# A change to a kernel

A Trainium2 kernel in raw Bass. Each change is traced through the code before it is run; then its result is given, and at the end why.

## The inputs

The reference program's inputs, by name, type and shape:

~~~text
x: float32 [6250, 256]
src: int32 [100000]
dst: int32 [100000]
edge_attr_64: float32 [100000, 64]
edge_type_6: int32 [100000]
edge_weight: float32 [100000]
node_type_3: int32 [6250]
L0_gnn_ln_g: float32 [256]
L0_gnn_ln_b: float32 [256]
L0_gnn_Wq: float32 [256, 256]
L0_gnn_bq: float32 [256]
L0_gnn_Wk: float32 [256, 256]
L0_gnn_bk: float32 [256]
L0_gnn_Wv: float32 [256, 256]
L0_gnn_bv: float32 [256]
L0_gnn_Wo: float32 [256, 256]
L0_gnn_bo: float32 [256]
L0_gnn_Wdk: float32 [256, 64]
L0_gnn_bdk: float32 [256]
L0_gnn_Wdv: float32 [256, 64]
L0_gnn_bdv: float32 [256]
L1_gnn_Wk: float32 [3, 256, 256]
L1_gnn_bk: float32 [3, 256]
L1_gnn_Wq: float32 [3, 256, 256]
L1_gnn_bq: float32 [3, 256]
L1_gnn_Wv: float32 [3, 256, 256]
L1_gnn_bv: float32 [3, 256]
L1_gnn_Wa: float32 [3, 256, 256]
L1_gnn_ba: float32 [3, 256]
L1_gnn_rel_pri: float32 [6, 4]
L1_gnn_rel_att: float32 [6, 4, 64, 64]
L1_gnn_rel_msg: float32 [6, 4, 64, 64]
L1_gnn_skip: float32 [3]
L1_gnn_ln_g: float32 [3, 256]
L1_gnn_ln_b: float32 [3, 256]
~~~

## The kernel

This version passes the check below. Parts that the changes do not touch are left out, as marked.

~~~python
from contextlib import ExitStack
import numpy as np
import concourse.bass as bass
from concourse import mybir
F32 = mybir.dt.float32
F32R = mybir.dt.float32r
BF16 = mybir.dt.bfloat16
I32 = mybir.dt.int32
ALU = mybir.AluOpType
ACT = mybir.ActivationFunctionType
AX = mybir.AxisListType.X
ds = bass.ds
P = 128
N, E, D, R = 6250, 100000, 256, 64
TYPES, RELS, HEADS = 3, 6, 4
DK = D // HEADS
HALF = D // P
# ... lines 18 to 43 left out
class Item:
    def __init__(self, i, off, unroll):
        self.i, self.off, self.unroll = i, off, unroll
    def slot(self, depth):
        return self.off % depth
    def prev(self, n=1):
        return Item(self.i, self.off - n, self.unroll)
# ... lines 51 to 59 left out
def wait(eng, sem, item, lag=0, per=1, extra=0):
    value = item.count(lag, per, extra)
    if not (isinstance(value, int) and value <= 0):
        eng.wait_ge(sem, value)
# ... lines 64 to 132 left out
        before = nc.snapshot_sems()
# ... lines 134 to 139 left out
        c.update(w1=w1, w1_loaded=w1_loaded)
# ... lines 141 to 147 left out
        c.update(w2=w2, w2_loaded=w2_loaded)
        edges_1(nc, c)
        nodes_out(nc, c)
def prepare(nc, c):
# ... lines 152 to 154 left out
    with ExitStack() as ctx:
# ... lines 156 to 218 left out
        with nc.Block() as block:
# ... lines 220 to 283 left out
            def _(dve):
# ... lines 285 to 376 left out
                for j in range(0, GROUPS, LANE_STEP):
                    some = slice(j, j + LANE_STEP)
# ... lines 379 to 396 left out
                link(dve.tensor_tensor(len_f[:], hi_f[:], lo_f, ALU.subtract))
# ... lines 398 to 401 left out
                link(dve.tensor_tensor(hi0_f[:], hi0_f[:], lo0_f[:], ALU.subtract))
# ... lines 403 to 418 left out
def nodes_0(nc, c):
# ... lines 420 to 422 left out
    with ExitStack() as ctx:
        def sb(name, shape, dt=F32):
            return ctx.enter_context(nc.sbuf_tensor(name, shape, dt))
        def ps(name, shape):
            return ctx.enter_context(nc.psum_tensor(name, shape, F32))
# ... lines 428 to 444 left out
        xnT_p = [ps(f"xnT_p{k}", [P, HALF, GROUP]) for k in range(2)]
        q_p = [ps(f"q_p{k}", [GROUP, D]) for k in range(2)]
        kv_p = [ps(f"kv_p{k}", [GROUP, 2 * D]) for k in range(2)]
# ... lines 448 to 456 left out
        qkv_summed, q_ready, kv_ready = sem("qkv0_summed"), sem("q0_ready"), sem("kv0_ready")
# ... lines 458 to 460 left out
        with nc.Block() as block:
# ... lines 462 to 494 left out
            def _(pool):
# ... lines 496 to 504 left out
                def last_part(it):
                    k = it.slot(4)
                    wait(pool, q_first, it)
                    pool.tensor_tensor(q_parts[k][0:GROUP, D:2 * D].bitcast(F32R), q[k][:], q_parts[k][0:GROUP, 0:D],
                                       ALU.subtract).then_inc(q_last, 1)
                run_stages(pool, GROUPS, ((2, residual), (7, last_part)), UN)
            @block.scalar
            def _(act):
# ... lines 513 to 541 left out
                def first_part(it):
                    k = it.slot(4)
                    wait(act, q_ready, it)
                    if not (isinstance(it.i, int) and it.index < UN):
                        act.wait_ge(q_stored[k], it.round(0) * 16)
                    act.copy(q_parts[k][0:GROUP, 0:D].bitcast(F32R), q[k][:]).then_inc(q_first, 1)
# ... lines 548 to 550 left out
            def _(dve):
# ... lines 552 to 592 left out
                def bias_q(it):
# ... lines 594 to 596 left out
                    dve.tensor_tensor(q[k][:], q_p[k % 2][:], b_qkv[0:GROUP, 0:D], ALU.add).then_inc(q_ready, 1)
# ... lines 598 to 611 left out
            def _(pe):
# ... lines 613 to 621 left out
                def project(it):
                    k = it.slot(4)
                    wait(pe, xnT_ready, it, per=HALF)
                    wait(pe, q_ready, it, 2)
                    wait(pe, kv_ready, it, 2)
                    for j in range(HALF):
                        pe.matmul(q_p[k % 2][:], xnT[k][:, j, :], w_qkv[:, j, 0:D], start=j == 0, stop=j == HALF - 1)
# ... lines 629 to 633 left out
def edges_0(nc, c):
    sem, sems = c["sem"], c["sems"]
    w0 = c["w0"]
    with ExitStack() as ctx:
        def sb(name, shape, dt=F32):
            return ctx.enter_context(nc.sbuf_tensor(name, shape, dt))
        def ps(name, shape, dt=F32):
            return ctx.enter_context(nc.psum_tensor(name, shape, dt))
# ... lines 642 to 667 left out
        gates_p = [ps(f"gates_p{t}", [P, 2 * D]) for t in range(T0)]
        qe_p = ps("qe_p", [P, T0, D])
        hotT_p = ps("hotT_p", [GROUP, T0, P], BF16)
        sum_p = ps("sum_p", [GROUP, 2, D])
# ... lines 672 to 685 left out
        with nc.Block() as block:
            @block.sync
            def _(sp):
# ... lines 689 to 699 left out
                def load(it):
# ... lines 701 to 730 left out
                    sp.reg_alu(done, 1, done, ALU.subtract)
# ... lines 732 to 762 left out
            def _(act):
                steps = chunk_steps(act, c["steps0"])
                def split_lead(it):
# ... lines 766 to 768 left out
                    act.copy(lead[k][:], feat[s][:]).then_inc(lead_ready, 1)
                def hot_out(it):
# ... lines 771 to 773 left out
                    act.copy(hotT[k][:], hotT_p[:]).then_inc(hotT_ready, 1)
# ... lines 775 to 801 left out
            def _(dve):
# ... lines 803 to 814 left out
                dve.tensor_tensor(w_rest[:], w_raw[:], w_lead[:], ALU.subtract).then_inc(w_ready, 1)
                for h in range(2):
                    row = slice(h * R + BIAS_REST, h * R + BIAS_REST + 1)
                    dve.tensor_tensor(b_rows[row, :], b_raw[row, :], b_lead[row, :], ALU.subtract).then_inc(w_ready, 1)
                steps = chunk_steps(dve, c["steps0"])
                def one_hot(it):
# ... lines 821 to 827 left out
                def same_block(it):
                    s = it.slot(U)
                    last = s if isinstance(it.i, int) and it.index == 0 else it.prev().slot(U)
# ... lines 831 to 838 left out
                def split_rest(it):
# ... lines 840 to 842 left out
                    dve.tensor_tensor(rest[k][:], feat[s][:], lead[k][:], ALU.subtract).then_inc(rest_ready, 1)
# ... lines 844 to 853 left out
                def add_total(it):
# ... lines 855 to 859 left out
                    dve.scalar_tensor_tensor(total[s][:], total[it.prev().slot(U)][:], keep[s][:],
# ... lines 861 to 876 left out
                run_chunks(dve, steps, ((2, q_times_k), (2, messages), (2, scores), (0, one_hot), (0, same_block),
                                        (0, split_rest), (2, weights), (3, add_total)))
            @block.tensor
            def _(pe):
                pe.wait_ge(w_ready, 3)
                steps = chunk_steps(pe, c["steps0"])
                def turn(it):
                    wait(pe, hot_ready, it)
                    wait(pe, hotT_ready, it, 1)
                    for t in range(T0):
                        ins = pe.transpose(hotT_p[:, t, :], hot[it.slot(4)][:, t, :], ident16[:])
                    ins.then_inc(hotT_turned, 1)
                def edge_gates(it):
                    k = it.slot(2)
                    wait(pe, rest_ready, it)
                    for pair in range(PAIR):
                        for at in (2 * pair, 2 * pair + 1):
                            if not (isinstance(it.i, int) and it.index == 0):
                                pe.wait_ge(gates_ready, it.count(2, T0, at + 1))
                        tiles = [(TILE_ORDER[2 * pair + h], slice(h * R, (h + 1) * R)) for h in range(2)]
                        for t, rows in tiles:
                            pe.matmul(gates_p[t][:], ones_r[rows, :], b_rows[rows, :], start=True, stop=False)
                        for t, rows in tiles:
                            pe.matmul(gates_p[t][:], lead[k][rows, pair, :], w_lead[rows, :], start=False, stop=False)
                        for t, rows in tiles:
                            pe.matmul(gates_p[t][:], lead[k][rows, pair, :], w_rest[rows, :], start=False, stop=False)
                        for t, rows in tiles:
                            pe.matmul(gates_p[t][:], rest[k][rows, pair, :], w_lead[rows, :],
                                      start=False, stop=True).then_inc(gates_summed, 1)
                def q_of_edges(it):
                    k, s = it.slot(2), it.slot(U)
                    wait(pe, hotT_ready, it)
                    wait(pe, qk_ready, it, 1)
                    for t in range(T0):
                        for j in range(2):
                            ins = pe.matmul(qe_p[:, t, :], hotT[k][:, t, :],
                                            q_blk[s][0:GROUP, j * D:(j + 1) * D].bitcast(F32R),
                                            start=j == 0, stop=j == 1)
                    ins.then_inc(qe_ready, 1)
                def sum_messages(it):
                    k = it.slot(2)
                    wait(pe, hot_w_ready, it)
                    wait(pe, msg_ready, it)
                    wait(pe, total_ready, it, 1)
                    for t in range(T0):
                        ins = pe.matmul(sum_p[:, k, :], hot_w[k][:, t, :], msg[k][:, t, :],
                                        start=t == 0, stop=t == T0 - 1)
                    ins.then_inc(msg_summed, 1)
                run_chunks(pe, steps, ((1, edge_gates), (3, sum_messages), (1, q_of_edges), (0, turn)))
def nodes_1(nc, c):
    sem, sems = c["sem"], c["sems"]
    w0 = c["w0"]
    UN = 4
    KINDS = TYPES * HALF
    with ExitStack() as ctx:
        def sb(name, shape, dt=F32):
            return ctx.enter_context(nc.sbuf_tensor(name, shape, dt))
        def ps(name, shape):
            return ctx.enter_context(nc.psum_tensor(name, shape, F32))
        w_o, w_raw, a_raw, prior, bias = (c["w1"][name] for name in ("w_o", "w_kvq1", "a_rel", "prior", "b_kvq1"))
        w_lead, w_rest = sb("w1_lead", [P, KINDS, 3 * D], F32R), sb("w1_rest", [P, KINDS, 3 * D], F32R)
        a_lead, a_rest = sb("a_lead", [P, HALF, RELS, P], F32R), sb("a_rest", [P, HALF, RELS, P], F32R)
        who_in = [sb(f"who_in{k}", [P, 2], I32) for k in range(UN)]
        who_out = [sb(f"who_out{k}", [P, 2], I32) for k in range(UN)]
        agg_xh = [sb(f"agg_xh{k}", [P, 2 * D]) for k in range(UN)]
        aggT = [sb(f"aggT{k}", [P, HALF, P]) for k in range(2)]
        x1h1 = [sb(f"x1h1_{k}", [P, 2 * D]) for k in range(UN)]
        x1, h1 = [t[:, 0:D] for t in x1h1], [t[:, D:2 * D] for t in x1h1]
        stat = [sb(f"stat_h1_{k}", [P, 6]) for k in range(UN)]
        mv = [sb(f"mv_h1_{k}", [P, 2]) for k in range(UN)]
        std = [sb(f"std_h1_{k}", [P, 1]) for k in range(UN)]
        rstd = [sb(f"rstd_h1_{k}", [P, 1]) for k in range(UN)]
        shift = [sb(f"shift_h1_{k}", [P, 1]) for k in range(UN)]
        hT_lead = [sb(f"hT_lead{k}", [P, HALF, P], F32R) for k in range(2)]
        hT_rest = [sb(f"hT_rest{k}", [P, HALF, P], F32R) for k in range(2)]
        kv = [sb(f"kv1{k}", [P, 2 * D]) for k in range(UN)]
        q = [sb(f"q1{k}", [P, D]) for k in range(2)]
        qT_lead = [sb(f"qT_lead{k}", [P, HALF, P], F32R) for k in range(2)]
# ... lines 955 to 967 stand in the diff
        aggT_turned, aggT_ready, out_summed = sem("aggT_turned"), sem("aggT_ready"), sem("out_summed")
        x1_ready, stat_ready, mean_ready, std_ready = sem("x1_ready"), sem("stat1"), sem("mean1"), sem("std1")
        rstd_ready, shift_ready, h1_ready = sem("rstd1"), sem("shift1"), sem("h1_ready")
        hT_turned, hT_lead_ready, hT_split = sem("hT_turned"), sem("hT_lead"), sem("hT_split")
        kv_summed, kv_ready, q_summed, q_ready = sem("kv1_summed"), sem("kv1_ready"), sem("q1_summed"), sem("q1_ready")
        qT_turned, qT_lead_ready, qT_split = sem("qT_turned"), sem("qT_lead"), sem("qT_split")
        rel_summed, rel_act, rel_dve = sem("rel_summed"), sem("rel_act"), sem("rel_dve")
        x_stored, kv_stored, rel_stored = sems("x1_stored", UN), sems("kv1_stored", UN), sems("qrel_stored", 2)
        held = sem("node1_held")
        qrel_rows = c["qrel_d"].rearrange("(n r) d -> n (r d)", r=RELS)
        def of_head(k, h):
            return qrel[k][:].rearrange("n (r h e) -> n r h e", r=RELS, h=HEADS)[:, :, h, :]
        def rounds(eng, sem_list, it, depth, per=16):
            if not (isinstance(it.i, int) and it.index < depth):
                if depth == UN:
                    eng.wait_ge(sem_list[it.slot(UN)], it.round(0) * per)
                else:
                    wait_pair(eng, sem_list, it)
        with nc.Block() as block:
            @block.sync
            def _(sp):
                def load_in(it):
                    k = it.slot(UN)
                    rows = ds(it.index * P, P)
                    rounds(sp, gathered, it, UN)
                    sp.sem_inc(held, 1)
                    sp.dma_start(who_in[k][:], c["who_d"][rows, :]).then_inc(who_in_loaded[k], 16)
                def load_out(it):
                    k = it.slot(UN)
                    rows = ds(it.index * P, P)
                    rounds(sp, kv_stored, it, UN)
                    sp.sem_inc(held, 1)
                    if not (isinstance(it.i, int) and it.index < UN):
                        wait_pair(sp, rel_stored, it.prev(2))
                        sp.sem_inc(held, 1)
                    sp.dma_start(who_out[k][:], c["who_d"][rows, :]).then_inc(who_out_loaded[k], 16)
                def store_x(it):
                    k = it.slot(UN)
                    rows = ds(it.index * P, P)
                    wait(sp, h1_ready, it)
                    sp.sem_inc(held, 1)
                    sp.dma_start(c["x1h1_d"][rows, :], x1h1[k][:]).then_inc(x_stored[k], 16)
                run_stages(sp, BATCHES, ((0, load_in), (5, store_x), (4, load_out)), UN)
                for k in range(UN):
                    sp.wait_ge(x_stored[k], 16 * len(range(k, BATCHES, UN)))
                    sp.wait_ge(kv_stored[k], 16 * len(range(k, BATCHES, UN)))
                for k in range(2):
                    sp.wait_ge(rel_stored[k], 16 * len(range(k, BATCHES, 2)))
            @block.gpsimd
            def _(pool):
                def gather(it):
                    k = it.slot(UN)
                    wait_slot(pool, who_in_loaded, it)
                    pool.sem_inc(held, 1)
                    wait(pool, x1_ready, it, UN)
                    pool.sem_inc(held, 1)
                    pool.indirect_dma_start(agg_xh[k][:], None, c["agg_xh_d"][0:NP, :],
                                            bass.IndirectOffsetOnAxis(ap=who_in[k][:, 0:1], axis=0)
                                            ).then_inc(gathered[k], 16)
                def scatter_kv(it):
                    k = it.slot(UN)
                    wait_slot(pool, who_out_loaded, it)
                    pool.sem_inc(held, 1)
                    wait(pool, kv_ready, it)
                    pool.sem_inc(held, 1)
                    pool.indirect_dma_start(c["kv1_d"], bass.IndirectOffsetOnAxis(ap=who_out[k][:, 1:2], axis=0),
                                            kv[k][:], None, bounds_check=NP - 1, oob_is_err=False
                                            ).then_inc(kv_stored[k], 16)
                def scatter_rel(it):
                    k = it.slot(2)
                    wait(pool, rel_act, it)
                    pool.sem_inc(held, 1)
                    wait(pool, rel_dve, it)
                    pool.sem_inc(held, 1)
                    pool.indirect_dma_start(qrel_rows, bass.IndirectOffsetOnAxis(ap=who_out[it.slot(UN)][:, 1:2], axis=0),
                                            qrel[k][:], None, bounds_check=NP - 1, oob_is_err=False
                                            ).then_inc(rel_stored[k], 16)
                run_stages(pool, BATCHES, ((0, gather), (6, scatter_kv), (7, scatter_rel)), UN)
            @block.scalar
            def _(act):
                act.copy(w_lead[:], w_raw[:]).then_inc(w_lead_ready, 1)
                act.wait_ge(scaled, RELS * HALF)
                act.copy(a_lead[:], a_raw[:]).then_inc(w_lead_ready, 1)
                def agg_out(it):
                    k = it.slot(2)
                    wait(act, aggT_turned, it)
                    wait(act, out_summed, it, 2)
                    act.copy(aggT[k][:], aggT_p).then_inc(aggT_ready, 1)
                def root(it):
                    k = it.slot(UN)
                    wait(act, mean_ready, it)
                    wait(act, shift_ready, it, UN)
                    act.activation(std[k][:], mv[k][:, 1:2], ACT.Sqrt, bias=c["eps"][:]).then_inc(std_ready, 1)
                def relu(it):
                    k = it.slot(UN)
                    wait(act, shift_ready, it)
                    rounds(act, x_stored, it, UN)
                    wait(act, hT_turned, it, UN)
                    act.activation(h1[k], x1[k], ACT.Relu, bias=shift[k][:], scale=rstd[k][:]).then_inc(h1_ready, 1)
# ... lines 1067 to 1074 stand in the diff
                    wait(act, rel_summed, it, 2, per=HEADS)
                    act.copy(qT_lead[k][:], qT_p).then_inc(qT_lead_ready, 1)
                def rel_out(it):
                    k = it.slot(2)
                    wait(act, rel_summed, it, per=HEADS)
                    rounds(act, rel_stored, it, 2)
                    for h in range(ON_ACT):
                        ins = act.copy(of_head(k, h), rel_p[h][:])
                    ins.then_inc(rel_act, 1)
                run_stages(act, BATCHES, ((3, relu), (4, h_lead), (6, q_lead), (2, root), (1, agg_out), (7, rel_out)), UN)
            @block.vector
            def _(dve):
                for r in range(RELS):
                    for a in range(HALF):
                        dve.tensor_scalar(a_raw[:, a, r, :], a_raw[:, a, r, :], prior[:, a, r:r + 1], DK ** -0.5,
                                          ALU.mult, ALU.mult).then_inc(scaled, 1)
                dve.wait_ge(w_lead_ready, 1)
                dve.tensor_tensor(w_rest[:], w_raw[:], w_lead[:], ALU.subtract).then_inc(w_ready, 1)
                dve.wait_ge(scaled, RELS * HALF)
                dve.wait_ge(w_lead_ready, 2)
                dve.tensor_tensor(a_rest[:], a_raw[:], a_lead[:], ALU.subtract).then_inc(w_ready, 1)
                kind = dve.alloc_register("bias_kind")
                def residual(it):
                    k = it.slot(UN)
                    wait(dve, out_summed, it)
                    rounds(dve, x_stored, it, UN)
                    dve.tensor_tensor(x1[k], agg_p[:, 1, :], agg_xh[k][:, D:2 * D], ALU.add).then_inc(x1_ready, 1)
                    wait(dve, x1_ready, it)
                    dve.bn_stats(stat[k][:], x1[k]).then_inc(stat_ready, 1)
                    wait(dve, stat_ready, it)
                    dve.sem_inc(held, 1)
                    wait(dve, shift_ready, it, UN)
                    dve.sem_inc(held, 1)
                    dve.bn_aggr(mv[k][:], stat[k][:]).then_inc(mean_ready, 1)
                def scale(it):
                    k = it.slot(UN)
                    wait(dve, std_ready, it)
                    wait(dve, h1_ready, it, UN)
                    dve.reciprocal(rstd[k][:], std[k][:]).then_inc(rstd_ready, 1)
                    wait(dve, rstd_ready, it)
                    dve.scalar_tensor_tensor(shift[k][:], mv[k][:, 0:1], -1.0, rstd[k][:],
                                             ALU.mult, ALU.mult).then_inc(shift_ready, 1)
# ... lines 1117 to 1124 stand in the diff
                    t = dve.snap(kind, min_val=0, max_val=TYPES - 1)
                    wait(dve, kv_summed, it)
                    dve.sem_inc(held, 1)
                    rounds(dve, kv_stored, it, UN)
                    dve.sem_inc(held, 1)
                    dve.tensor_tensor(kv[k][:], kv_p[:], bias[:, ds(t, 1), 0:2 * D].rearrange("p o n -> p (o n)"),
                                      ALU.add).then_inc(kv_ready, 1)
                    wait(dve, q_summed, it)
# ... lines 1133 to 1139 stand in the diff
                    k = it.slot(2)
                    wait(dve, qT_lead_ready, it)
                    wait(dve, rel_summed, it, 2, per=HEADS)
                    dve.tensor_tensor(qT_rest[k][:], qT_p, qT_lead[k][:], ALU.subtract).then_inc(qT_split, 1)
                def rel_out(it):
                    k = it.slot(2)
                    wait(dve, rel_summed, it, per=HEADS)
                    rounds(dve, rel_stored, it, 2)
                    for h in range(ON_ACT, HEADS):
                        ins = dve.tensor_copy(of_head(k, h), rel_p[h][:])
                    ins.then_inc(rel_dve, 1)
                run_stages(dve, BATCHES, ((3, scale), (2, residual), (4, h_rest), (6, q_rest), (5, kvq_out),
                                          (7, rel_out)), UN)
            @block.tensor
            def _(pe):
                kind = pe.alloc_register("weight_kind")
                def turn_agg(it):
                    k = it.slot(UN)
                    wait_slot(pe, gathered, it)
                    wait(pe, x1_ready, it, 1)
                    for j in range(HALF):
                        ins = pe.transpose(aggT_p[:, j, :], agg_xh[k][:, j * P:(j + 1) * P], c["ident"][:])
                    ins.then_inc(aggT_turned, 1)
                def out_project(it):
                    k = it.slot(2)
                    wait(pe, aggT_ready, it)
                    for j in range(HALF):
                        ins = pe.matmul(agg_p[:, 1, :], aggT[k][:, j, :], w_o[:, j, :],
                                        start=j == 0, stop=j == HALF - 1)
                    ins.then_inc(out_summed, 1)
                def turn_h(it):
# ... lines 1171 to 1176 stand in the diff
                def project(it):
                    k = it.slot(2)
                    pe.reg_load(kind, c["type_of"][0:1, ds(it.index, 1)])
                    t = pe.snap(kind, min_val=0, max_val=TYPES - 1)
                    wait(pe, hT_split, it)
                    if isinstance(it.i, int) and it.index == 0:
                        pe.wait_ge(w_ready, 2)
                    def sum_parts(dst, cols):
                        for a in range(HALF):
                            lead, rest = hT_lead[k][:, a, :], hT_rest[k][:, a, :]
                            row = ds(t * HALF + a, 1)
                            pe.matmul(dst, lead, w_lead[:, row, cols], start=a == 0, stop=False)
                            pe.matmul(dst, lead, w_rest[:, row, cols], start=False, stop=False)
                            ins = pe.matmul(dst, rest, w_lead[:, row, cols], start=False, stop=a == HALF - 1)
# ... lines 1191 to 1200 stand in the diff
                def relate(it):
                    k = it.slot(2)
                    wait(pe, qT_split, it)
                    wait(pe, rel_act, it, 1)
                    wait(pe, rel_dve, it, 1)
                    for a in range(HALF):
                        pair = [(rel_p[2 * a + b][:], slice(b * DK, (b + 1) * DK)) for b in range(2)]
                        for dst, rows in pair:
                            pe.matmul(dst, qT_lead[k][rows, a, :], a_lead[rows, a, :, rows], start=True, stop=False)
                        for dst, rows in pair:
                            pe.matmul(dst, qT_lead[k][rows, a, :], a_rest[rows, a, :, rows], start=False, stop=False)
                        for dst, rows in pair:
                            pe.matmul(dst, qT_rest[k][rows, a, :], a_lead[rows, a, :, rows],
                                      start=False, stop=True).then_inc(rel_summed, 1)
                run_stages(pe, BATCHES, ((2, out_project), (4, turn_h), (6, turn_q), (5, project), (1, turn_agg),
                                         (7, relate)), UN)
def edges_1(nc, c):
    sem, sems = c["sem"], c["sems"]
    w0 = c["w0"]
    with ExitStack() as ctx:
        def sb(name, shape, dt=F32):
            return ctx.enter_context(nc.sbuf_tensor(name, shape, dt))
        def ps(name, shape, dt=F32):
            return ctx.enter_context(nc.psum_tensor(name, shape, dt))
        LANE = 32
        spread_head = sb("spread_head", [T1 * LANE, HEADS, SEG])
        zeros = sb("edge1_zeros", [P, T1, HEADS])
        rec = [sb(f"rec1{k}", [P, T1, 4]) for k in range(U)]
        key = [sb(f"key{k}", [SEG, CH1]) for k in range(U)]
        qrel = [sb(f"qrel1{k}", [SEG, D]) for k in range(U)]
        par = [sb(f"par1{k}", [P, 3]) for k in range(U)]
        kv = [sb(f"kv1c{k}", [P, T1, 2 * D]) for k in range(U)]
        far = [sb(f"far{k}", [SEG, T1, P]) for k in range(4)]
        hot = [sb(f"hot1{k}", [P, T1, SEG]) for k in range(U)]
        hotT = [sb(f"hotT1{k}", [SEG, T1, P]) for k in range(4)]
        qk = [sb(f"qk1{k}", [P, T1, HEADS, DK]) for k in range(2)]
        lanes = [sb(f"score_lanes{k}", [P, T1, LANE]) for k in range(4)]
        score = [t[:, :, 0:HEADS] for t in lanes]
        scoreT = [sb(f"scoreT{k}", [T1 * LANE, P]) for k in range(2)]
        junk = [sb(f"masked_scores{k}", [SEG, HEADS, T1, P]) for k in range(2)]
        top = [sb(f"top{k}", [SEG, HEADS]) for k in range(U)]
        old = [sb(f"old{k}", [SEG, HEADS]) for k in range(U)]
        peak = [sb(f"peak{k}", [SEG, HEADS]) for k in range(U)]
        drop = [sb(f"drop{k}", [SEG, HEADS]) for k in range(U)]
        fade = [sb(f"fade{k}", [SEG, HEADS]) for k in range(U)]
        diff = [sb(f"diff{k}", [P, T1, HEADS]) for k in range(2)]
        capped = [sb(f"capped{k}", [P, T1, HEADS]) for k in range(2)]
        wv = [sb(f"wv{k}", [P, T1, HEADS, DK + 1]) for k in range(2)]
        faded = [sb(f"faded{k}", [SEG, HEADS, DK + 1]) for k in range(2)]
        acc = [sb(f"acc{k}", [SEG, HEADS, DK + 1]) for k in range(U)]
        qe_p = ps("qe1_p", [P, 4, D])
        score_p = ps("score_p", [SEG, T1, HEADS, P])
        scoreT_p = ps("scoreT_p", [T1 * LANE, P])
        peak_p = ps("peak_p", [P, T1, HEADS])
        sum_p = ps("sum1_p", [SEG, HEADS, DK + 1])
        const_loaded, filled = sem("edge1_consts"), sem("edge1_filled")
        loaded, gathered = sems("edge1_loaded", U), sems("kv1_gathered", U)
        far_ready, hot_ready, hotT_ready = sem("far1"), sem("hot1"), sem("hotT1")
        qe_ready, qk_ready, score_ready = sem("qe1"), sem("qk1"), sem("score1")
        score_turned, scoreT_ready, spread_ready = sem("score_turned"), sem("scoreT_ready"), sem("score_spread")
        top_ready, old_ready, peak_ready, drop_ready = sem("top_ready"), sem("old_ready"), sem("peak_ready"), sem("drop_ready")
        of_edge_ready, diff_ready, capped_ready = sem("peak_of_edge"), sem("diff_ready"), sem("capped_ready")
        weight_ready, fade_ready, wv_ready = sem("weight1"), sem("fade_ready"), sem("wv_ready")
        summed, faded_ready, acc_ready = sem("wv_summed"), sem("faded_ready"), sem("acc_ready")
        stored, held = sem("acc_stored"), sem("edge1_held")
        LOADS, FILLS = 4, U + 5
        with nc.Block() as block:
            @block.sync
            def _(sp):
                for t in range(T1):
                    sp.dma_start(spread_head[t * LANE:(t + 1) * LANE, :, :], w0["spread_head"]).then_inc(const_loaded, 16)
                steps = chunk_steps(sp, c["steps1"])
                blk, k_in, first, n, at, row, later, done = (sp.alloc_register(name + "1") for name in (
                    "blk", "k_in", "first", "n", "at", "row", "later", "done"))
                used = [sp.alloc_register(f"used1{k}") for k in range(U)]
                sp.reg_mov(blk, 0)
                sp.reg_mov(k_in, 0)
                def load(it):
# ... lines 1279 to 1310 left out
                    sp.reg_alu(done, 1, done, ALU.subtract)
# ... lines 1312 to 1326 left out
            def _(pool):
# ... lines 1328 to 1340 left out
                def fade_acc(it):
                    s, last = it.slot(U), it.prev().slot(U)
# ... lines 1343 to 1349 left out
            def _(act):
# ... lines 1351 to 1382 left out
                def scoreT_out(it):
                    wait(act, score_turned, it)
                    wait(act, spread_ready, it, 2)
                    act.copy(scoreT[it.slot(2)][:], scoreT_p[:]).then_inc(scoreT_ready, 1)
                run_chunks(act, steps, ((4, weights), (4, weigh), (2, scoreT_out), (0, distances), (0, transposed_hot),
                                        (4, fades)))
            @block.vector
            def _(dve):
                for k in range(U):
                    dve.memset(peak[k][:], 0.0)
                    dve.memset(acc[k][:], 0.0).then_inc(filled, 1)
                dve.memset(zeros[:], 0.0).then_inc(filled, 1)
                for k in range(4):
                    dve.memset(lanes[k][:], 0.0).then_inc(filled, 1)
                dve.wait_ge(filled, FILLS)
                steps = chunk_steps(dve, c["steps1"])
                def one_hot(it):
                    s = it.slot(U)
                    wait_slot(dve, loaded, it, LOADS)
                    wait(dve, summed, it, U)
                    dve.scalar_tensor_tensor(hot[s][:],
                                             c["iota"][:].rearrange("p (o n) -> p o n", o=1).to_broadcast([P, T1, SEG]),
                                             par[s][:, 1:2], rec[s][:, :, 2:3].to_broadcast([P, T1, SEG]),
                                             ALU.add, ALU.is_equal).then_inc(hot_ready, 1)
                def q_times_k(it):
                    k, s = it.slot(2), it.slot(U)
                    wait(dve, qe_ready, it)
                    wait_slot(dve, gathered, it, T1)
                    wait(dve, score_ready, it, 2)
                    dve.tensor_tensor(qk[k][:].rearrange("p t h e -> p t (h e)"), qe_p[:, 0:T1, :], kv[s][:, :, 0:D],
                                      ALU.mult).then_inc(qk_ready, 1)
                def scores(it):
                    wait(dve, qk_ready, it)
                    wait(dve, diff_ready, it, 4)
                    dve.tensor_reduce(score[it.slot(4)], qk[it.slot(2)][:], AX, ALU.add).then_inc(score_ready, 1)
                def maxima(it):
                    k, s = it.slot(2), it.slot(U)
                    wait(dve, spread_ready, it)
                    dve.sem_inc(held, 1)
                    wait(dve, far_ready, it)
                    dve.sem_inc(held, 1)
                    wait(dve, top_ready, it, 2, per=HEADS)
                    dve.sem_inc(held, 1)
                    wait(dve, peak_ready, it, U)
                    dve.sem_inc(held, 1)
                    for h in range(HEADS):
                        dve.tensor_tensor_reduce(junk[k][:, h], score_p[:, :, h, :], far[it.slot(4)][:], 1.0, -BIG,
                                                 ALU.subtract, ALU.max, top[s][:, h:h + 1]).then_inc(top_ready, 1)
                def old_peak(it):
                    s = it.slot(U)
                    wait(dve, drop_ready, it, U)
                    wait(dve, peak_ready, it, 1)
                    dve.tensor_tensor(old[s][:], peak[it.prev().slot(U)][:],
                                      par[s][0:SEG, 2:3].to_broadcast([SEG, HEADS]), ALU.add).then_inc(old_ready, 1)
                def new_peak(it):
                    s = it.slot(U)
                    wait(dve, old_ready, it)
                    wait(dve, top_ready, it, per=HEADS)
                    wait(dve, of_edge_ready, it, U)
                    dve.scalar_tensor_tensor(peak[s][:], top[s][:], FLOOR, old[s][:], ALU.max,
                                             ALU.max).then_inc(peak_ready, 1)
                def peak_drop(it):
                    s = it.slot(U)
                    wait(dve, peak_ready, it)
                    wait(dve, fade_ready, it, U)
                    dve.tensor_tensor(drop[s][:], old[s][:], peak[s][:], ALU.subtract).then_inc(drop_ready, 1)
                def below_peak(it):
                    wait(dve, of_edge_ready, it)
                    wait(dve, capped_ready, it, 2)
                    dve.tensor_tensor(diff[it.slot(2)][:], score[it.slot(4)], peak_p[:],
                                      ALU.subtract).then_inc(diff_ready, 1)
                def cap(it):
                    wait(dve, diff_ready, it)
                    wait(dve, weight_ready, it, 2)
                    dve.tensor_tensor(capped[it.slot(2)][:], diff[it.slot(2)][:], zeros[:],
                                      ALU.min).then_inc(capped_ready, 1)
                def add_acc(it):
                    wait(dve, summed, it)
                    wait(dve, faded_ready, it)
# ... lines 1462 to 1468 stand in the diff
                pe.wait_ge(filled, FILLS)
                steps = chunk_steps(pe, c["steps1"])
                def q_of_edges(it):
                    k, s = it.slot(4), it.slot(U)
                    wait(pe, hotT_ready, it)
                    wait(pe, qk_ready, it, 1)
                    for t in range(T1):
                        ins = pe.matmul(qe_p[:, t, :], hotT[k][:, t, :], qrel[s][:], start=True, stop=True)
                    ins.then_inc(qe_ready, 1)
                def turn_scores(it):
                    wait(pe, score_ready, it)
                    wait(pe, scoreT_ready, it, 1)
                    pe.transpose(scoreT_p[:], lanes[it.slot(4)][:].rearrange("p t c -> p (t c)"),
                                 c["ident"][:]).then_inc(score_turned, 1)
                def spread(it):
                    k = it.slot(2)
                    wait(pe, scoreT_ready, it)
                    wait(pe, top_ready, it, 1, per=HEADS)
                    for h in range(HEADS):
                        for t in range(T1):
                            rows = slice(t * LANE, (t + 1) * LANE)
                            ins = pe.matmul(score_p[:, t, h, :], spread_head[rows, h, :], scoreT[k][rows, :],
                                            start=True, stop=True)
                    ins.then_inc(spread_ready, 1)
                def peaks_of_edges(it):
                    k = it.slot(4)
                    wait(pe, peak_ready, it)
                    wait(pe, diff_ready, it, 1)
                    for t in range(T1):
                        ins = pe.matmul(peak_p[:, t, :], hotT[k][:, t, :], peak[it.slot(U)][:],
                                        start=True, stop=True)
                    ins.then_inc(of_edge_ready, 1)
                def sum_values(it):
                    k, s = it.slot(2), it.slot(U)
                    wait(pe, wv_ready, it)
                    wait(pe, hot_ready, it)
                    wait(pe, acc_ready, it, 1)
                    for t in range(T1):
                        ins = pe.matmul(sum_p[:], hot[s][:, t, :], wv[k][:, t].rearrange("p h e -> p (h e)"),
                                        start=t == 0, stop=t == T1 - 1)
                    ins.then_inc(summed, 1)
                run_chunks(pe, steps, ((5, sum_values), (1, q_of_edges), (2, turn_scores), (3, peaks_of_edges),
                                       (2, spread)))
def nodes_out(nc, c):
    sem, sems = c["sem"], c["sems"]
    w0 = c["w0"]
    UN = 4
    KINDS = TYPES * HALF
    ROW = HEADS * (DK + 1)
    with ExitStack() as ctx:
        def sb(name, shape, dt=F32):
            return ctx.enter_context(nc.sbuf_tensor(name, shape, dt))
        def ps(name, shape):
            return ctx.enter_context(nc.psum_tensor(name, shape, F32))
        m_rel, w_raw, typed, skip = (c["w2"][name] for name in ("m_rel", "w_a", "typed", "skip"))
        w_a = sb("w_a", [P, KINDS, D])
        gain, keep_h = sb("gain", [P, TYPES]), sb("keep_h", [P, TYPES])
        who_in = [sb(f"who_in_o{k}", [P, 2], I32) for k in range(UN)]
        who_out = [sb(f"who_out_o{k}", [P, 2], I32) for k in range(UN)]
        acc = [sb(f"acc_in{k}", [P, RELS * ROW]) for k in range(UN)]
        x1h1 = [sb(f"x1h1_o{k}", [P, 2 * D]) for k in range(UN)]
        x1, h1 = [t[:, 0:D] for t in x1h1], [t[:, D:2 * D] for t in x1h1]
        type_f, keep_b = sb("type_of_f", [1, BATCHES]), sb("keep_of_batch", [P, BATCHES])
        of_kind = sb("batch_of_kind", [P, TYPES, BATCHES])
        keep_diag = [sb(f"keep_diag{k}", [P, P]) for k in range(2)]
        b_part = [sb(f"b_a_part{j}", [P, TYPES, D], BF16) for j in range(PARTS)]
        b_rest = sb("b_a_rest", [P, TYPES, D])
        b_rows, one_rows = sb("b_a_rows", [P, TYPES, D], BF16), sb("one_rows", [P, P], BF16)
        ones_f = sb("ones_f", [1, P])
        other = [sb(f"other{k}", [P, D]) for k in range(UN)]
        mass = [sb(f"mass_o{k}", [P, RELS * HEADS]) for k in range(2)]
        inv = [sb(f"inv{k}", [P, RELS * HEADS]) for k in range(2)]
        here = [sb(f"here{k}", [P, RELS]) for k in range(2)]
        count = [sb(f"count{k}", [P, 1]) for k in range(UN)]
        most = [sb(f"count_or_one{k}", [P, 1]) for k in range(UN)]
        present = [sb(f"present{k}", [P, 1]) for k in range(UN)]
# ... lines 1545 to 1556 left out
        meanT_p = [ps(f"meanT_p{k}", [P, 2, HALF, P]) for k in range(PAIRS)]
        tT_p = ps("tT_p", [P, HALF, P])
        trans_p = [ps(f"trans_p{k}", [P, 2 * D]) for k in range(2)]
# ... lines 1560 to 1583 left out
        with nc.Block() as block:
# ... lines 1585 to 1646 left out
            def _(act):
# ... lines 1648 to 1655 left out
                def mean_out(it):
                    k = it.slot(2)
                    wait(act, tT_summed, it, 2)
                    for pair in range(PAIRS):
                        act.wait_ge(meanT_turned, it.count(1, PAIRS, pair + 1))
                        act.copy(meanT[k][:, 2 * pair:2 * pair + 2], meanT_p[pair][:]).then_inc(meanT_ready, 1)
                def sum_out(it):
# ... lines 1663 to 1665 left out
                    act.copy(tT[k][:], tT_p[:]).then_inc(tT_ready, 1)
# ... lines 1667 to 1679 left out
            def _(dve):
# ... lines 1681 to 1703 left out
                dve.tensor_tensor(b_rest[:], typed[:, :, 0:D], b_part[0][:], ALU.subtract).then_inc(bias_ready, 1)
# ... lines 1705 to 1707 left out
                dve.tensor_tensor(b_part[2][:], b_rest[:], b_part[1][:], ALU.subtract).then_inc(bias_ready, 1)
                dve.wait_ge(bias_ready, TYPES + 4)
                dve.wait_ge(rows_filled, 2)
                for j in range(PARTS):
                    row = slice(j * LANE, j * LANE + 1)
# ... lines 1713 to 1850 left out
def device_arrays(a):
# ... lines 1852 to 1858 left out
    rec[:, 0] = padded(f("src").astype(np.int32, copy=False), EP)
    rec[:, 1] = padded(f("dst").astype(np.int32, copy=False), EP, RELS * N)
    rec[:, 2] = padded(f("edge_type_6").astype(np.int32, copy=False), EP)
# ... lines 1862 to 1864 left out
    for h in range(HEADS):
        rows = slice(h % 2 * DK, h % 2 * DK + DK)
# ... lines 1867 to 1877 left out
    return {
# ... lines 1879 to 1883 left out
        "node_type": padded(f("node_type_3").astype(np.int32, copy=False), NP)[None, :],
# ... lines 1885 to 1925 left out
~~~

## The check

Each version is built for the chip and then run in the instruction-level simulator with its race detector on. The run must end, and the outputs must be finite and agree with the reference within bounds. A version can fail by a data race, a semaphore race, a deadlock, NaN or inf, wrong values, a read of memory that it has not written, or a refusal by the build. The simulator fills memory that was never written with NaN and refuses most reads of bytes that still belong to an earlier tile.

## Change 1, to the kernel above

~~~diff
--- before.py
+++ after.py
@@ -955,13 +955,13 @@
         qT_rest = [sb(f"qT_rest{k}", [P, HALF, P], F32R) for k in range(2)]
         qrel = [sb(f"qrel{k}", [P, RELS * D]) for k in range(2)]
         agg_p = ps("agg_out_p", [P, 2, D])
-        hT_p = ps("hT_p", [P, HALF, P])
+        turned_p = ps("hT_qT_p", [P, 2, HALF, P])
+        hT_p, qT_p = turned_p[:, 0], turned_p[:, 1]
         kv_p = ps("kv1_p", [P, 2 * D])
-        q_p = ps("q1_p", [P, 2, D])
+        q_p = ps("q1_p", [P, D])
         ON_ACT = 3
         rel_p = [ps(f"rel_p{h}", [P, RELS, DK]) for h in range(HEADS)]
         aggT_p = agg_p[:, 0, :].rearrange("p (a n) -> p a n", a=HALF)
-        qT_p = q_p[:, 1, :].rearrange("p (a n) -> p a n", a=HALF)
         scaled, w_lead_ready, w_ready = sem("a_rel_scaled"), sem("w1_leads"), sem("w1_split")
         who_in_loaded, who_out_loaded = sems("who_in_loaded", UN), sems("who_out_loaded", UN)
         gathered = sems("agg_xh_gathered", UN)
@@ -1067,8 +1067,9 @@
                 def h_lead(it):
                     k = it.slot(2)
                     wait(act, hT_turned, it)
+                    wait(act, qT_turned, it.prev(2))
                     wait(act, q_summed, it, 2)
-                    act.copy(hT_lead[k][:], hT_p[:]).then_inc(hT_lead_ready, 1)
+                    act.copy(hT_lead[k][:], hT_p).then_inc(hT_lead_ready, 1)
                 def q_lead(it):
                     k = it.slot(2)
                     wait(act, qT_turned, it)
@@ -1117,8 +1118,9 @@
                 def h_rest(it):
                     k = it.slot(2)
                     wait(dve, hT_lead_ready, it)
+                    wait(dve, qT_lead_ready, it.prev(2))
                     wait(dve, q_summed, it, 2)
-                    dve.tensor_tensor(hT_rest[k][:], hT_p[:], hT_lead[k][:], ALU.subtract).then_inc(hT_split, 1)
+                    dve.tensor_tensor(hT_rest[k][:], hT_p, hT_lead[k][:], ALU.subtract).then_inc(hT_split, 1)
                 def kvq_out(it):
                     k = it.slot(UN)
                     dve.reg_load(kind, c["type_of"][0:1, ds(it.index, 1)])
@@ -1133,7 +1135,7 @@
                     dve.sem_inc(held, 1)
                     wait(dve, qT_turned, it, 2)
                     dve.sem_inc(held, 1)
-                    dve.tensor_tensor(q[it.slot(2)][:], q_p[:, 0, :],
+                    dve.tensor_tensor(q[it.slot(2)][:], q_p[:],
                                       bias[:, ds(t, 1), 2 * D:3 * D].rearrange("p o n -> p (o n)"),
                                       ALU.add).then_inc(q_ready, 1)
                 def q_rest(it):
@@ -1171,6 +1173,7 @@
                     k = it.slot(UN)
                     wait(pe, h1_ready, it)
                     wait(pe, hT_split, it, 1)
+                    wait(pe, qT_split, it.prev(3))
                     for j in range(HALF):
                         ins = pe.transpose(hT_p[:, j, :], h1[k][:, j * P:(j + 1) * P], c["ident"][:])
                     ins.then_inc(hT_turned, 1)
@@ -1191,10 +1194,11 @@
                         return ins
                     wait(pe, kv_ready, it, 1)
                     sum_parts(kv_p[:], slice(0, 2 * D)).then_inc(kv_summed, 1)
-                    wait(pe, qT_split, it, 1)
-                    sum_parts(q_p[:, 0, :], slice(2 * D, 3 * D)).then_inc(q_summed, 1)
+                    wait(pe, q_ready, it, 1)
+                    sum_parts(q_p[:], slice(2 * D, 3 * D)).then_inc(q_summed, 1)
                 def turn_q(it):
                     wait(pe, q_ready, it)
+                    wait(pe, qT_split, it, 1)
                     for j in range(HALF):
                         ins = pe.transpose(qT_p[:, j, :], q[it.slot(2)][:, j * P:(j + 1) * P], c["ident"][:])
                     ins.then_inc(qT_turned, 1)
@@ -1462,7 +1466,7 @@
                     wait(dve, stored, it, U, per=16)
                     dve.tensor_tensor(acc[it.slot(U)][:], faded[it.slot(2)][:], sum_p[:], ALU.add).then_inc(acc_ready, 1)
                 run_chunks(dve, steps, ((2, q_times_k), (3, old_peak), (4, below_peak), (2, scores), (4, cap),
-                                        (3, maxima), (5, add_acc), (3, new_peak), (0, one_hot), (3, peak_drop)))
+                                        (3, maxima), (3, new_peak), (5, add_acc), (3, peak_drop), (0, one_hot)))
             @block.tensor
             def _(pe):
                 pe.wait_ge(const_loaded, 16 * T1)
~~~

### Trace

1. Hunks in order.
 - Allocation: `hT_p` and `qT_p` become halves of a new `turned_p` [P,2,HALF,P], 2*2*128*4 = 2048 B. `q_p` shrinks to [P,D], 1024 B.
 - ACT `h_lead`: adds a wait on `qT_turned` for `it.prev(2)` and reads `hT_p` as an AP.
 - DVE `h_rest`: adds a wait on `qT_lead_ready` for `it.prev(2)`.
 - DVE `kvq_out`: reads `q_p[:]`.
 - PE `turn_h`: adds a wait on `qT_split` for `it.prev(3)`.
 - PE `project`: the wait before the q sum changes from `qT_split` lag 1 to `q_ready` lag 1.
 - PE `turn_q`: adds a wait on `qT_split` lag 1.
 - `edges_1` DVE order: `new_peak` moves before `add_acc`, and `peak_drop` before `one_hot`.

2. Space and shapes. Before, banks were agg 1, hT 1, kv 1, q 1, rel 4, which makes 8. The 1 KiB `hT_p` followed by the 2 KiB `kv_p` shows that tensors take whole banks, since a packed layout would split `kv_p`. After the change: agg 1, turned 1, kv 1, q 1, rel 4, again 8. `turned_p[:, 0]` is [P,2,128], matching `hT_lead[k][:]`, and partial indexing is also used in `junk[k][:, h]`. Every access to these banks comes from PE, ACT or DVE, and all three may reach PSUM. The reads are fp32.

3. Meaning of the counts. The body of `count` is left out. `it.count(1, PAIRS, pair + 1)` waits for the current item, so count = (index+1-lag)*per+extra. Hence `it.prev(2)` with lag 0 gives index-1, meaning item index-2 is done. For index 0 or 1 the value is -1 or 0 and `wait` skips it. `prev(3)` is skipped for indices 0 to 2. Guards such as `isinstance(it.i, int) and it.index < UN` imply that loop items have index 4 or more, so dynamic values stay positive.

4. Shared bank, middle step n with i = n-4. PE runs H(i), Q(i-2), project(i-1). ACT runs h_lead(i), then q_lead(i-2). DVE runs h_rest(i), q_rest(i-2), then kvq_out(i-1). Two different engines in one bank and quadrant collide even at disjoint columns, as the Trainium skill's PSUM page states, so every cross pair needs an order.
 - Can H(i) meet old readers? It waits for `hT_split` of i-1 and, by `wait(pe, qT_split, it.prev(3))`, for q_rest(i-3). Those come after h_lead(i-1) and q_lead(i-3) through the lead semaphores. All four old readers are finished.
 - Can Q(i-2) meet h_lead(i), since H(i) has already raised `hT_turned`? `wait(act, qT_turned, it.prev(2))` holds ACT until Q(i-2) is complete.
 - Can h_rest(i) on DVE meet q_lead(i-2) on ACT? h_rest waits for `qT_lead_ready` of i-2, so ACT has left the bank.
 - Can q_rest(i-2) meet h_lead(i+1)? The latter needs H(i+1), which waited for `qT_split` of i-2. That pair is ordered.

5. First trips. Step 4 runs H(0), step 5 runs H(1) after `hT_split` >= 1, with no Q yet. Step 6 runs H(2) after `hT_split` >= 2, then Q(0) on `q_ready` >= 1. h_lead(2) waits for `qT_turned` >= 1, and h_rest(2) for `qT_lead_ready` >= 1. Step 7 runs H(3), which waits for `qT_split` >= 1. The values fit.

6. Last trips, B = BATCHES. At step B+4 there is no H(B), so Q(B-2) loses the protection that H gave. Can it meet h_rest(B-1) from step B+3? Q(B-2) waits for `q_ready` of B-2, raised by kvq_out(B-2), which DVE runs after h_rest(B-1) in step B+3. This leans on DVE finishing in order. The Trainium skill's VectorE page says a following op does not start until the pipe is empty, and its TensorE page calls this queue strict FIFO; that page's read-after-write warning concerns data of one engine's next op, not a read by an earlier op finished two ops before. h_rest(B-1) is followed by q_rest(B-3) and kvq_out(B-2), both with semaphore waits. The same ordering carries `memset(peak)` before the counted `memset(acc)`, which the check accepts. h_lead(B-1) ended before h_rest(B-1). At step B+5, Q(B-1) waits for `qT_split` of B-2, so both readers of qT are finished.

7. Could the new waits close a cycle? In step n, h_lead(i) needs Q(i-2), which needs kvq_out(i-2) and q_rest(i-3), both DVE work of step n-1. kvq_out(i-2) needs project(i-2), PE work of step n-1. h_rest(i) needs q_lead(i-2), which needs relate(i-4) of step n-1. PE passes Q(i-2) before it reaches project(i-1), whose `hT_split` of i-1 is from step n-1. H(i) needs h1 of i, which ACT's relu gave in step n-1. DVE's residual(i+2) needs out_project(i+2), the first PE work of step n, fed by agg_out of step n-1. Every edge goes back a step or earlier inside the step, so no cycle forms.

8. `q_p` and the removed wait. The q sum now writes a bank that only kvq_out reads, and `wait(pe, q_ready, it, 1)` covers exactly that read. The SBUF `q` slot is kept by kvq_out's `qT_turned` lag 2. `hT_lead` and `hT_rest` are kept by `q_summed` lag 2; `qT_lead` and `qT_rest` by `rel_summed` lag 2. The removed wait also stood ahead of `turn_q`'s overwrite of `qT_p`, and `turn_q` now has that wait itself.

9. Accumulation bits. Would transposes in `turned_p` clear bits of an open group? Neither half accumulates, and kv and q groups live in other banks. Every half is written by both j before its increment, so no unwritten byte is read.

10. `edges_1`, `new_peak` before `add_acc`. new_peak(n-3) needs `old_ready` and `top_ready` of its item, both earlier in the DVE step, and `of_edge_ready` lag U. None needs add_acc(n-5). add_acc needs sum_values(n-5), first on PE, which needs `acc_ready` of n-6 and `wv_ready`. PE's later peaks_of_edges(n-3) needs new_peak and diff(n-4), both now earlier than add_acc. The Pool's fade_acc body is left out; its printed consumer only asks for `faded_ready`.

11. `peak_drop` before `one_hot`. peak_drop(n-3) waits for `peak_ready` and `fade_ready` lag U. one_hot(n) feeds PE sum_values(n), which comes five steps later. Nothing before one_hot on DVE needs hot(n). Operand hazards keep their self-waits (`top_ready`, `old_ready`, `peak_ready`). The waits in `load` are left out, but the moved ops other than one_hot read no loaded slot.

12. Weighing. The riskiest new access is PE's qT transpose beside ACT's hT read in one bank, closed by `wait(act, qT_turned, it.prev(2))`; the tail Q(B-2) rests on `wait(pe, q_ready, it)` and DVE order. No printed line gives a race or a cycle. The residual risk lies in the unprinted `count` and `run_stages`. The forecast is that the version should pass.

Verdict before the run: it passes the check (chance of passing: 90 in 100).

### Result

The version passed the check.

## Why change 1 passed

A near version failed with a data race:

~~~text
PsumBankConflict: PSUM bank conflict (core 0): Activation READ(hT_qT_p) and the earlier PE WRITE(hT_qT_p) both use PSUM bank 1, partitions 0-31, and nothing orders them: the earlier instruction is PE instruction #7312 and engine Activation is only synchronized with PE instructions through #7310.
Prior Instruction I-8946 :  PE Matmult out=[dt.float32@hT_qT_p_set+384:[[512, 128], [1, 128]]] in=[dt.float32@ident_set:[[128, 128], [1, 128]], dt.float32@q10_set+128:[[256, 128], [1, 128]]] start_tensor_calc=True stop_tensor_calc=True is_transpose=True tile_size=(128, 128) tile_position=(0, 0)  update:S[qT_turned]++1
[cut]
~~~

From that version to this one:

~~~diff
--- before.py
+++ after.py
@@ -1068,4 +1068,5 @@
                     k = it.slot(2)
                     wait(act, hT_turned, it)
+                    wait(act, qT_turned, it.prev(2))
                     wait(act, q_summed, it, 2)
                     act.copy(hT_lead[k][:], hT_p).then_inc(hT_lead_ready, 1)
@@ -1118,4 +1119,5 @@
                     k = it.slot(2)
                     wait(dve, hT_lead_ready, it)
+                    wait(dve, qT_lead_ready, it.prev(2))
                     wait(dve, q_summed, it, 2)
                     dve.tensor_tensor(hT_rest[k][:], hT_p, hT_lead[k][:], ALU.subtract).then_inc(hT_split, 1)
@@ -1172,4 +1174,5 @@
                     wait(pe, h1_ready, it)
                     wait(pe, hT_split, it, 1)
+                    wait(pe, qT_split, it.prev(3))
                     for j in range(HALF):
                         ins = pe.transpose(hT_p[:, j, :], h1[k][:, j * P:(j + 1) * P], c["ident"][:])
~~~

The easiest place to break was the merged bank `turned_p`. With i the item of `turn_h`, PE runs `turn_h`(i) and then `turn_q`(i-2) in one step, while ACT is free to read `hT_p` once `hT_turned` rises. `wait(act, qT_turned, it.prev(2))` holds `h_lead`(i) until `turn_q`(i-2) has completed.

The near version lacked that line, and the checker reported it. The earlier PE write is at `hT_qT_p_set+384`, the `j` = 1 part of `qT_p` (256+128), from `q10_set+128`. ACT was synchronized only up to PE #7310, while the write was #7312. Two transposes per turn make #7310 likely the last `hT_p` transpose, and the reader likely `h_lead`, because `q_lead` waits for `qT_turned` itself.

The other two waits close cross pairs that the message does not name. `wait(dve, qT_lead_ready, it.prev(2))` separates `h_rest`(i) from `turn_q`(i-2) and from `q_lead`(i-2). `wait(pe, qT_split, it.prev(3))` keeps `turn_h`(i) off the readers of `qT_p` for i-3. Their absence alone was not run.

The deciding rule is in the message and in the Trainium skill's PSUM page: two engines in one bank and quadrant need an order, even at different columns.

The trace in hindsight. The forecast was right. Step 4 decided it, with the pair and line that the near run confirms. One claim needs correction: step 6 says "a following op does not start until the pipe is empty". The VectorE page adds that an op that is not held starts earlier. In the last steps `turn_q`(B-2) has no semaphore from `h_rest`(B-1) itself; it has `qT_split` of B-3 and `q_ready` of B-2, raised by later DVE instructions, so that order rests on the strict FIFO. The pass settles this for the checker; the chip is not run. Step 3's `count` formula, the schedule of `run_stages`, and step 10 on `fade_acc` rest on left-out lines. The counts in steps 2, 5 and 7 recount correctly, and the pass settles the deadlock doubt for the simulated run.

To carry over. When two PSUM tensors are merged into one bank, pair every PE write of either half with every ACT and DVE read or write of either half, and the ACT accesses with the DVE accesses, and find what orders each pair, here a wait. Trace the last trips separately, where a stage that carried a wait no longer runs.
